# A change to a kernel

A Trainium2 kernel in Tile for eight cores. Each change is traced through the code before it is run; then its result is given, and at the end why.

## The inputs

From the reference program:

~~~python
kernel_name = 'mk_early_fusion_d1_tok_img1024_r4_c20d71'
~~~

The reference program's inputs, by name, type and shape, before any split over the cores:

~~~text
x: bfloat16 [64, 3, 112, 112]
txt: bfloat16 [64, 32, 256]
L0_tok_W1: bfloat16 [768, 256]
L0_tok_b1: bfloat16 [256]
L0_tok_W2: bfloat16 [256, 256]
L0_tok_b2: bfloat16 [256]
L0_attn_w_attn: bfloat16 [768, 256]
L0_attn_w_proj: bfloat16 [256, 256]
L0_ffn_ln1_w: bfloat16 [256]
L0_ffn_ln1_b: bfloat16 [256]
L0_ffn_ln2_w: bfloat16 [256]
L0_ffn_ln2_b: bfloat16 [256]
L0_ffn_attn_gate_w: bfloat16 [256, 8]
L0_ffn_q_w: bfloat16 [8, 256, 128]
L0_ffn_q_b: bfloat16 [8, 128]
L0_ffn_k_w: bfloat16 [256, 128]
L0_ffn_k_b: bfloat16 [128]
L0_ffn_v_w: bfloat16 [256, 128]
L0_ffn_v_b: bfloat16 [128]
L0_ffn_o_w: bfloat16 [8, 128, 256]
L0_ffn_o_b: bfloat16 [8, 256]
L0_ffn_rel_table: bfloat16 [129, 128]
L0_ffn_ff_gate_w: bfloat16 [256, 16]
L0_ffn_ff_w1: bfloat16 [16, 256, 128]
L0_ffn_ff_b1: bfloat16 [16, 128]
L0_ffn_ff_w2: bfloat16 [16, 128, 256]
L0_ffn_ff_b2: bfloat16 [16, 256]
~~~

## The kernel

This version passes the check below.

~~~python
from contextlib import nullcontext
import concourse.bass as bass
import concourse.tile as tile
from concourse import bass_isa, mybir
from concourse.masks import make_identity
BF = mybir.dt.bfloat16
F32 = mybir.dt.float32
AF = mybir.ActivationFunctionType
ALU = mybir.AluOpType
AX = mybir.AxisListType
NI = 8
T = 81
NT = NI * T
D = 256
P = 108
NTILE = NT // P
EPS = 1e-5
SHIFT = 56.0
RC_LO, RC_HI = 1e-36, 1e33
NPE = (5, 10)
ACT_E = (6, 8, 10, 12, 14)
EORD = tuple(range(16))
LAG = 2
PEG = (0, 1, 2, 3)
AHEAD = {("consts", 1): -200}
GRP = (((0, 3),), ((0, 2), (2, 1)))
def input_shard_spec():
    return {
        "x": (("core_a", "core_b", "hbm"), None, None, None),
        "txt": (("core_a", "core_b", "hbm"), None, None),
    }
def kernel(tc: tile.TileContext, ins: dict, outs: list) -> None:
    nc = tc.nc
    out = outs[0]
    W = {k: v for k, v in ins.items()}
    with (
        tc.tile_pool(name="const", bufs=1) as cp,
        tc.tile_pool(name="work", bufs=2) as wp,
        tc.tile_pool(name="psa", bufs=1, space=bass.MemoryType.PSUM) as ppa,
        tc.tile_pool(name="ps2", bufs=2, space=bass.MemoryType.PSUM) as pp2,
        tc.tile_pool(name="ps1", bufs=2, space=bass.MemoryType.PSUM) as pp1,
    ):
        ecm = tc.tile_pool(name="early", bufs=1)
        ep = ecm.__enter__()
        def ps_acc():
            return ppa.tile([128, 1024], F32, name="acc")
        def ps_up():
            return pp2.tile([128, 512], F32, name="up")
        half_now = [1]
        def ps_one(shape, dt=F32):
            return pp1.tile(shape, dt, name="one%d" % half_now[0])
        xs = ep.tile([112, 3, 8, 112], BF, name="xs")
        xap = ins["x"][:, :, :, :].rearrange("b c (gq py) w -> b gq c (py w)", py=8)
        for c in range(3):
            nc.sync.dma_start(out=xs[:, c].rearrange("p a w -> p (a w)"), in_=xap[:, :, c, :])
        nc.scalar.preload_act_table_set("natural_log_exp_and_others")
        w1 = ep.tile([128, 6, D], BF, name="w1")
        nc.sync.dma_start(out=w1[:], in_=W["L0_tok_W1"][:, :].rearrange("(kc p) d -> p kc d", p=128))
        warm = ep.tile([128, 512], BF, name="warm")
        nc.vector.memset(warm[:], 0.0)
        ident = cp.tile([128, 128], BF, name="ident")
        make_identity(nc, ident[:])
        wps = ps_one([128, 512])
        c01 = cp.tile([T, 4, T], BF, name="c01")
        nc.gpsimd.memset(c01[:], 1.0)
        nc.gpsimd.affine_select(out=c01[:], in_=c01[:], pattern=[[0, 4], [1, T]], compare_op=ALU.is_ge, fill=0.0, base=0, channel_multiplier=-1)
        mneg = cp.tile([128, 4, T], BF, name="mneg")
        nc.gpsimd.memset(mneg[:], 0.0)
        nc.gpsimd.affine_select(out=mneg[:T], in_=mneg[:T], pattern=[[0, 4], [1, T]], compare_op=ALU.is_ge, fill=-30000.0, base=0, channel_multiplier=-1)
        kk = ep.tile([T, 1], F32, name="kk")
        nc.gpsimd.iota(kk[:], pattern=[[0, 1]], base=1 - T, channel_multiplier=1, allow_small_or_imprecise_dtypes=True)
        wk = cp.tile([T, 16], F32, name="wk")
        for hd in range(16):
            nc.gpsimd.memset(wk[:, hd:hd + 1], 2.0 ** (-0.5 * (hd + 1)))
        nc.vector.tensor_scalar_mul(wk[:], wk[:], kk[:])
        for k in range(7):
            nc.tensor.matmul(wps[:], warm[:, 0:128], warm[:], start=True, stop=True)
        HORD = [8 * m + 2 * r + par for r in range(4) for m in range(2) for par in range(2)]
        last = nc.scalar.activation(wk[:], wk[:], AF.Exp)
        with tc.issue_after(last.ins):
            tsilu = nc.scalar.preload_act_table_set("silu_and_others")
        vrow = ep.tile([34, 128], BF, name="vrow")
        o = 0
        VOFF = {}
        for nm, n in (("L0_ffn_ln1_w", 2), ("L0_ffn_ln1_b", 2), ("L0_ffn_ln2_w", 2),
                      ("L0_ffn_ln2_b", 2), ("L0_ffn_q_b", 8), ("L0_ffn_k_b", 1), ("L0_ffn_v_b", 1), ("L0_ffn_ff_b1", 16)):
            VOFF[nm] = (o, n)
            o += n
        def load_vec(eng, nm):
            o, n = VOFF[nm]
            a = W[nm]
            eng.dma_start(out=vrow[o:o + n, :], in_=a[:, :] if len(a.shape) == 2 else a[:].rearrange("(n p) -> n p", p=128))
        b1row = ep.tile([2, 128], BF, name="b1row")
        nc.sync.dma_start(out=b1row[:], in_=W["L0_tok_b1"][:].rearrange("(n p) -> n p", p=128))
        w2 = ep.tile([128, 2, D], BF, name="w2")
        nc.sync.dma_start(out=w2[:], in_=W["L0_tok_W2"][:, :].rearrange("(kc p) d -> p kc d", p=128))
        txt = ep.tile([128, 2, D], BF, name="txt")
        nc.sync.dma_start(out=txt[:], in_=ins["txt"][:, :, :].rearrange("(a b) t d -> (b t) a d", a=2))
        b2 = ep.tile([128, D], BF, name="b2")
        nc.vector.memset(b2[:], 0.0)
        nc.sync.dma_start(out=b2[0:1, :], in_=W["L0_tok_b2"][:].rearrange("(o d) -> o d", o=1))
        wa = ep.tile([128, 6, D], BF, name="wa")
        nc.sync.dma_start(out=wa[:], in_=W["L0_attn_w_attn"][:, :].rearrange("(oc p) c -> p oc c", p=128))
        wpn = ep.tile([128, 2, D], BF, name="wpn")
        nc.sync.dma_start(out=wpn[:], in_=W["L0_attn_w_proj"][:, :].rearrange("(oc p) c -> p oc c", p=128))
        for nm in VOFF:
            load_vec(nc.gpsimd, nm)
        kw = cp.tile([128, 2, 128], BF, name="kw")
        nc.sync.dma_start(out=kw[:], in_=W["L0_ffn_k_w"][:, :].rearrange("(c p) h -> p c h", p=128))
        vw = cp.tile([128, 2, 128], BF, name="vw")
        nc.sync.dma_start(out=vw[:], in_=W["L0_ffn_v_w"][:, :].rearrange("(c p) h -> p c h", p=128))
        rt = ep.tile([128, 2, 128], BF, name="rt")
        nc.sync.dma_start(out=rt[:, 0, :], in_=W["L0_ffn_rel_table"][0:128, :])
        nc.sync.dma_start(out=rt[0:1, 1, :], in_=W["L0_ffn_rel_table"][128:129, :])
        agw = cp.tile([128, 2, 8], BF, name="agw")
        nc.sync.dma_start(out=agw[:], in_=W["L0_ffn_attn_gate_w"][:, :].rearrange("(c p) h -> p c h", p=128))
        qw = cp.tile([128, 8, 2, 128], BF, name="qw")
        nc.sync.dma_start(out=qw[:].rearrange("p e c h -> p (e c) h"), in_=W["L0_ffn_q_w"][:, :, :].rearrange("e (c p) h -> p (e c) h", p=128))
        ow = cp.tile([128, 8, D], BF, name="ow")
        nc.sync.dma_start(out=ow[:], in_=W["L0_ffn_o_w"][:, :, :].rearrange("e h d -> h e d"))
        ob = cp.tile([8, D], BF, name="ob")
        nc.sync.dma_start(out=ob[:], in_=W["L0_ffn_o_b"][:, :])
        fgw = cp.tile([128, 2, 16], BF, name="fgw")
        nc.sync.dma_start(out=fgw[:], in_=W["L0_ffn_ff_gate_w"][:, :].rearrange("(c p) h -> p c h", p=128))
        fb2 = cp.tile([16, D], BF, name="fb2")
        nc.sync.dma_start(out=fb2[:], in_=W["L0_ffn_ff_b2"][:, :])
        fw1 = cp.tile([128, 16, 2, 128], BF, name="fw1")
        nc.sync.dma_start(out=fw1[:].rearrange("p e c h -> p (e c) h"), in_=W["L0_ffn_ff_w1"][:, :, :].rearrange("e (c p) h -> p (e c) h", p=128))
        fw2 = cp.tile([128, 16, D], BF, name="fw2")
        nc.sync.dma_start(out=fw2[:], in_=W["L0_ffn_ff_w2"][:, :, :].rearrange("e h d -> h e d"))
        eps_t = cp.tile([128, 1], F32, name="eps_t")
        nc.vector.memset(eps_t[:], EPS)
        eps2_t = cp.tile([128, 1], F32, name="eps2_t")
        nc.vector.memset(eps2_t[:], EPS * EPS)
        shift_t = cp.tile([128, 1], F32, name="shift_t")
        nc.vector.memset(shift_t[:], -SHIFT)
        ones = cp.tile([128, 1], BF, name="ones")
        nc.vector.memset(ones[:], 1.0)
        pm = cp.tile([128, 2], F32, name="pm")
        nc.vector.reduce_sum(
            pm[:].rearrange("p (a o) -> p a o", o=1),
            ident[:].rearrange("p (b a r) -> p a b r", a=2, r=16), axis=AX.XY)
        Sel = ep.tile([128, 4 * T], BF, name="Sel")
        nc.vector.memset(Sel[:], 0.0)
        for i in range(4):
            nc.vector.tensor_copy(Sel[32 * i:32 * i + 32, i * T + 49:(i + 1) * T], ident[32 * i:32 * i + 32, 32 * i:32 * i + 32])
        imask = ep.tile([128, 4, T], BF, name="imask")
        nc.vector.memset(imask[:], 0.0)
        nc.vector.memset(imask[0:1, :, 0:49], 1.0)
        nc.vector.tensor_scalar_mul(pm[:], pm[:], 0.25)
        pT = ep.tile([128, 3, 784], BF, name="pT")
        xr = ep.tile([112, 3, 7, 8, 16], BF, name="xr")
        for c in range(3):
            nc.vector.tensor_copy(xr[:, c], xs[:, c].rearrange("p py (gw px) -> p gw py px", gw=7))
            tp = (ps_up() if c < 2 else ps_acc())[:].bitcast(BF)[:, 0:784].rearrange("p (gw q) -> p gw q", q=112)
            for gw in range(7):
                nc.tensor.transpose(tp[:, gw, :], xr[:, c, gw, :, :].rearrange("p a b -> p (a b)"), ident[:112, :112])
            nc.vector.tensor_copy(pT[:, c], tp.rearrange("p gw q -> p (gw q)"))
        b1T = ep.tile([128, 2], F32, name="b1T")
        tp = ps_one([128, 2], BF)
        nc.tensor.transpose(tp[:], b1row[:], ident[:2, :2])
        nc.vector.tensor_copy(b1T[:], tp[:])
        sT = ep.tile([128, 2, NI, T], BF, name="sT")
        nc.gpsimd.memset(sT[:, :, :, 49:], 0.0)
        half_now[0] = 0
        tps = [ps_one([128, 392]), ps_one([128, 392])]
        half_now[0] = 1
        for kc in range(6):
            for dh in range(2):
                nc.tensor.matmul(tps[dh][:], w1[:, kc, dh * 128:(dh + 1) * 128],
                                 pT[:, kc // 2].rearrange("p (n f) -> p f n", f=2)[:, kc % 2], start=(kc == 0), stop=(kc == 5))
        for b in range(0, NI, 4):
            for dh in range(2):
                with tc.issue_after(tsilu.ins):
                    last = nc.scalar.activation(
                        sT[:, dh, b:b + 4, 0:49].rearrange("p b (gh gw) -> p b gh gw", gw=7),
                        tps[dh][:].rearrange("p (gw b gh) -> p b gh gw", gw=7, b=8)[:, b:b + 4],
                        AF.Silu, bias=b1T[:, dh:dh + 1],
                    )
        with tc.issue_after(last.ins):
            tload = nc.scalar.preload_act_table_set("natural_log_exp_and_others")
        vT = cp.tile([128, 34], F32, name="vT")
        tp = ps_one([128, 34], BF)
        nc.tensor.transpose(tp[:], vrow[:], ident[:34, :34])
        nc.vector.tensor_copy(vT[:], tp[:])
        def vec(nm, i=0):
            return vT[:, VOFF[nm][0] + i:VOFF[nm][0] + i + 1]
        waT = cp.tile([128, 2, 768], BF, name="waT")
        wpT = cp.tile([128, 2, D], BF, name="wpT")
        def weights(_):
            for c in range(2):
                tp = ps_one([128, 768], BF)
                for oc in range(6):
                    nc.tensor.transpose(tp[:, oc * 128:(oc + 1) * 128], wa[:, oc, c * 128:(c + 1) * 128], ident[:])
                nc.scalar.copy(waT[:, c, :], tp[:])
            yield
        def weights2(_):
            tp = ps_one([128, 2, D], BF)
            for c in range(2):
                for oc in range(2):
                    nc.tensor.transpose(tp[:, c, oc * 128:(oc + 1) * 128], wpn[:, oc, c * 128:(c + 1) * 128], ident[:])
            nc.vector.tensor_copy(wpT[:], tp[:])
            yield
        SC = 128.0 ** -0.5
        R = cp.tile([128, 161 + 47], BF, name="R")
        rbe = cp.tile([128, 2], F32, name="rbe")
        vb16 = cp.tile([128, 17], BF, name="vb16")
        nb1 = cp.tile([128, 16], F32, name="nb1")
        def prep(_):
            tp = ps_one([128, 2, 128], BF)
            nc.tensor.transpose(tp[:, 0, :], rt[:, 0, :], ident[:])
            nc.tensor.transpose(tp[:, 1, 0:1], rt[0:1, 1, :], ident[0:1, 0:1])
            nc.vector.tensor_scalar_mul(rbe[:, 0:1], tp[:, 0, 0:1], SC)
            nc.vector.tensor_scalar_mul(rbe[:, 1:2], tp[:, 1, 0:1], SC)
            nc.vector.tensor_scalar_mul(R[:, 16:144], tp[:, 0, :], SC)
            nc.gpsimd.tensor_copy(R[:, 0:16], rbe[:, 0:1].to_broadcast([128, 16]))
            nc.gpsimd.tensor_copy(R[:, 144:208], rbe[:, 1:2].to_broadcast([128, 64]))
            o1 = VOFF["L0_ffn_ff_b1"][0]
            nc.gpsimd.tensor_copy(vb16[:, 0:16], vT[:, o1:o1 + 16])
            nc.gpsimd.tensor_copy(vb16[:, 16:17], vec("L0_ffn_v_b"))
            for e in ACT_E:
                nc.gpsimd.memset(vb16[:, e:e + 1], 0.0)
            nc.gpsimd.tensor_scalar_mul(nb1[:], vT[:, o1:o1 + 16], -1.0)
            yield
        Cm = cp.tile([8, D], BF, name="Cm")
        C2 = cp.tile([16, D], BF, name="C2")
        def consts(_):
            ps = ps_one([128, 2, 24])
            for dc in range(2):
                dsl = slice(dc * 128, (dc + 1) * 128)
                for e in range(8):
                    nc.tensor.matmul(ps[:, dc, e:e + 1], ow[:, e, dsl], vb16[:, 16:17], start=True, stop=True)
                for e in range(16):
                    nc.tensor.matmul(ps[:, dc, 8 + e:9 + e], fw2[:, e, dsl], vb16[:, e:e + 1], start=True, stop=True)
            cs = wp.tile([128, 2, 24], BF, name="cs", bufs=1)
            nc.vector.tensor_copy(cs[:], ps[:])
            yield
            for n, o, dst, add in ((8, 0, Cm, ob), (16, 8, C2, fb2)):
                tp = ps_one([n, 2, 128], BF)
                for dc in range(2):
                    nc.tensor.transpose(tp[:, dc, :], cs[:, dc, o:o + n], ident[:])
                nc.vector.tensor_tensor(dst[:], tp[:].rearrange("p a b -> p (a b)"), add[:], ALU.add)
            yield
        sTf = sT[:].rearrange("p c b t -> p c (b t)")
        h = cp.tile([P, NTILE, D], F32, name="h")
        h1 = cp.tile([P, NTILE, D], F32, name="h1")
        xT = cp.tile([128, 2, NT], BF, name="xT")
        Qm = cp.tile([128, 2, 2, NT], BF, name="Qm")
        kT = cp.tile([128, 2, NT], BF, name="kT")
        Vx = cp.tile([T, NI, 16, 17], BF, name="Vx")
        nc.gpsimd.tensor_copy(Vx[:, :, :, 16], wk[:].rearrange("p (o h) -> p o h", o=1).to_broadcast([T, NI, 16]))
        yT = cp.tile([128, 2, NT], BF, name="yT")
        x1T = cp.tile([128, 2, NT], BF, name="x1T")
        qT = cp.tile([128, 8, NT], BF, name="qT")
        k2T = cp.tile([128, 2, 372], BF, name="k2T")
        nc.gpsimd.memset(k2T[:, :, 324:], 0.0)
        V2 = cp.tile([128, NI, 128], BF, name="V2")
        PT2s = [cp.tile([128, 32 * T + 47], BF, name="PT2%d" % a) for a in range(2)]
        fbfs = [cp.tile([128, 32], BF, name="fbf%d" % a) for a in range(2)]
        G2s = [cp.tile([128, 3, 16], BF, name="G2%d" % a) for a in range(2)]
        for t in (V2, *PT2s, *fbfs, *G2s):
            nc.gpsimd.memset(t[64:128], 0.0)
        PTall = [[cp.tile([T, 16 * T + 47], BF, name="PT%d%d" % (a, k)) for k in range(3)] for a in range(2)]
        for t in PTall[0] + PTall[1]:
            nc.gpsimd.memset(t[:, 16 * T:], 0.0)
        for t in PT2s:
            nc.gpsimd.memset(t[0:64, 32 * T:], 0.0)
        ctT = cp.tile([128, 8, NT], BF, name="ctT")
        gT = cp.tile([8, NT], BF, name="gT")
        x2 = cp.tile([P, NTILE, D], F32, name="x2")
        hx = cp.tile([P, NTILE, D], F32, name="hx")
        x2T = cp.tile([128, 2, NT], BF, name="x2T")
        g2T = cp.tile([16, NT], BF, name="g2T")
        fins = {0: cp.tile([P, 3 * D], BF, name="fin0"), 3: cp.tile([P, 2 * D + 2], BF, name="fin3"), 5: cp.tile([P, D], BF, name="fin5")}
        nc.gpsimd.memset(fins[3][:, 2 * D:], 0.0)
        def bcast(dst, row):
            nc.sync.dma_start(out=dst, in_=row.to_broadcast([128, row.shape[1]]))
        class Norm:
            def __init__(self, ha, nm, sc=1.0, bias=None):
                self.nm, self.sc, self.bias = nm, sc, bias or eps_t
                self.mv = wp.tile([P, 3, 2], F32, name="mv" + nm)
                self.rs = wp.tile([P, 3], F32, name="rs" + nm)
            def tile(self, jj, src):
                st = wp.tile([P, 6], F32, name="st" + self.nm)
                nc.vector.bn_stats(st[:], src)
                nc.vector.bn_aggr(self.mv[:, jj, :], st[:])
                rsqrt(self.rs[:, jj:jj + 1], self.mv[:, jj, 1:2], self.nm, self.sc, self.bias)
        def rsqrt(dst, var, nm, sc=1.0, bias=None):
            ln = wp.tile([P, dst.shape[1]], F32, name="ln" + nm)
            nc.scalar.activation(ln[:], var, AF.Ln, bias=(bias or eps_t)[:P, :], scale=sc)
            nc.scalar.activation(dst, ln[:], AF.Exp, scale=-0.5)
        def to_T(srct, ha, norm, dstT, w=None, b=None, nm=""):
            tp = ps_one([128, 2, 324], BF)
            for jj in range(3):
                xb = wp.tile([P, D], BF, name="xb")
                nc.vector.tensor_scalar(xb[:], srct[:, ha * 3 + jj, :], norm.mv[:, jj, 0:1], norm.rs[:, jj:jj + 1], ALU.subtract, ALU.mult)
                for c in range(2):
                    nc.tensor.transpose(tp[:, c, jj * P:(jj + 1) * P], xb[:, c * 128:(c + 1) * 128], ident[:P, :P])
            sl = slice(ha * 324, (ha + 1) * 324)
            if w is None:
                nc.vector.tensor_copy(dstT[:, :, sl], tp[:])
            else:
                nc.vector.tensor_scalar(dstT[:, 0, sl], tp[:, 0, :], vec(w, 0), vec(b, 0), ALU.mult, ALU.add)
                nc.scalar.activation(dstT[:, 1, sl], tp[:, 1, :], AF.Identity, bias=vec(b, 1), scale=vec(w, 1))
        norms = {}
        def tok_out(ha):
            norms[ha] = Norm(ha, "a")
            for jj in range(3):
                j = ha * 3 + jj
                ps = ps_one([P, D])
                tl = slice(jj * P, (jj + 1) * P)
                nc.tensor.matmul(ps[:], Sel[:, tl], txt[:, ha, :], start=True, stop=False)
                nc.tensor.matmul(ps[:], imask[:].rearrange("o i t -> o (i t)")[:, tl], b2[:], start=False, stop=False)
                for c in range(2):
                    nc.tensor.matmul(ps[:], sTf[:, c, j * P:(j + 1) * P], w2[:, c, :], start=False, stop=(c == 1))
                nc.scalar.copy(h[:, j, :], ps[:])
                norms[ha].tile(jj, ps[:])
                yield
        def attn_qkv(ha):
            to_T(h, ha, norms[ha], xT)
            yield
            sl = slice(ha * 324, (ha + 1) * 324)
            for m in range(2):
                ps = ps_one([128, 324])
                for c in range(2):
                    nc.tensor.matmul(ps[:], waT[:, c, m * 128:(m + 1) * 128], xT[:, c, sl], start=(c == 0), stop=(c == 1))
                nc.scalar.activation(Qm[:, m, 0, sl], ps[:], AF.Copy, scale=pm[:, 0:1])
                nc.vector.tensor_scalar_mul(Qm[:, m, 1, sl], ps[:], pm[:, 1:2])
                ps = ps_up()[:, 0:324] if ha == 0 else ps_one([128, 324])[:]
                for c in range(2):
                    nc.tensor.matmul(ps, waT[:, c, 256 + m * 128:256 + (m + 1) * 128], xT[:, c, sl], start=(c == 0), stop=(c == 1))
                nc.vector.tensor_copy(kT[:, m, sl], ps)
                yield
        def attn_core(ha, safe=False):
            PTs = {}
            def mask_s(S, r):
                if r in PEG:
                    nc.tensor.matmul(S, ident[:], mneg[:].rearrange("p a q -> p (a q)"), start=True, stop=False, skip_group_check=True)
            def mask(PT, r):
                if r in PEG:
                    return
                P4 = PT[:, r * 324:(r + 1) * 324]
                if r == 0:
                    nc.vector.tensor_tensor(P4, P4, c01[:].rearrange("p a q -> p (a q)"), ALU.mult)
                else:
                    P4 = P4.rearrange("p (a q) -> p a q", a=4)
                    nc.gpsimd.affine_select(out=P4, in_=P4, pattern=[[0, 4], [1, T]], compare_op=ALU.is_ge, fill=0.0, base=0, channel_multiplier=-1)
            def exp_bias(r, S, PT):
                for b in range(4):
                    hd = HORD[r * 4 + b]
                    nc.vector.scalar_tensor_tensor(Sf[:, b * T:(b + 1) * T], distm[:], 2.0 ** (-0.5 * (hd + 1)), S[:, b * T:(b + 1) * T],
                                                   ALU.mult, ALU.add)
                exp_safe(PT[:, r * 324:(r + 1) * 324], 324)
            def scores(ii):
                s0 = (ha * 4 + ii) * T
                PT = PTs[ii] = PTall[ha][ii % 3]
                Ss = {2: ps_up(), 3: ps_up()}
                for r in (2, 3):
                    mask_s(Ss[r][:, 0:324], r)
                for m in range(2):
                    for r in (2, 3):
                        nc.tensor.matmul(Ss[r][:T, m * 162:(m + 1) * 162], kT[32 * r:32 * r + 32, m, s0:s0 + T],
                                         Qm[32 * r:32 * r + 32, m, :, s0:s0 + T], start=r not in PEG, stop=r not in PEG or m == 1,
                                         skip_group_check=True)
                for r in (2, 3):
                    if safe:
                        exp_bias(r, Ss[r][:T, 0:324], PT)
                        continue
                    nc.scalar.activation(PT[:, r * 324:(r + 1) * 324], Ss[r][:T, 0:324], AF.Exp)
                    mask(PT, r)
                S2 = ps_acc()
                for r in range(2):
                    mask_s(S2[:, 512 * r:512 * r + 324], r)
                for m in range(2):
                    for r in range(2):
                        o = 512 * r + 162 * m
                        nc.tensor.matmul(S2[:T, o:o + 162], kT[32 * r:32 * r + 32, m, s0:s0 + T],
                                         Qm[32 * r:32 * r + 32, m, :, s0:s0 + T], start=r not in PEG, stop=r not in PEG or m == 1,
                                         skip_group_check=True)
                if safe:
                    for r in range(2):
                        exp_bias(r, S2[:T, 512 * r:512 * r + 324], PT)
                else:
                    nc.scalar.activation(PT[:, 0:648].rearrange("p (a b) -> p a b", a=2),
                                         S2[:T, :].rearrange("p (a b) -> p a b", a=2)[:, :, 0:324], AF.Exp)
                    for r in range(2):
                        mask(PT, r)
            yb = wp.tile([T, 4, 16, 16], BF, name="yb")
            def values(ii):
                i = ha * 4 + ii
                PT = PTs[ii]
                yps = ps_one([128, 16, 17])
                for idx, hd in enumerate(HORD):
                    nc.tensor.matmul(yps[:, hd, :], PT[:, idx * T:idx * T + 128], Vx[:, i, hd, :], start=True, stop=True)
                rc = rcA[:, i, :]
                nc.vector.reciprocal(rc, yps[:T, :, 16])
                nc.vector.tensor_tensor(yb[:, ii], yps[:T, :, 0:16], rc.rearrange("p (a o) -> p a o", o=1).to_broadcast([T, 16, 16]), ALU.mult)
            def vproj(i2):
                ps = ps_one([128, 2, D])
                i0 = ha * 4 + i2 * 2
                for ii in range(2):
                    for c in range(2):
                        nc.tensor.matmul(ps[:T, ii, :], xT[:, c, (i0 + ii) * T:(i0 + ii + 1) * T], waT[:, c, 512:768], start=(c == 0), stop=(c == 1))
                pv = ps[:T].rearrange("p i (hh d) -> p i hh d", d=16)
                if safe:
                    nc.scalar.copy(Vx[:, i0:i0 + 2, :, 0:16], pv)
                    nc.vector.memset(Vx[:, i0:i0 + 2, :, 16:17], 1.0)
                else:
                    nc.vector.tensor_tensor(Vx[:, i0:i0 + 2, :, 0:16], pv,
                                            wk[:].rearrange("p (o h e) -> p o h e", o=1, e=1).to_broadcast([T, 2, 16, 16]), ALU.mult)
            scores(0)
            yield
            for ii in range(4):
                if ii < 3:
                    scores(ii + 1)
                    yield
                if ii < 2:
                    vproj(ii)
                    yield
                values(ii)
                yield
            tp = ps_one([128, 2, 4, 82], BF)
            for ii in range(4):
                for c in range(2):
                    nc.tensor.transpose(tp[:, c, ii, 0:T], yb[:, ii].rearrange("p a b -> p (a b)")[:, c * 128:(c + 1) * 128], ident[:T, :T])
            sl = slice(ha * 324, (ha + 1) * 324)
            nc.scalar.copy(yT[:, :, sl].rearrange("p c (i t) -> p c i t", t=T), tp[:, :, :, 0:T])
            norms[ha] = Norm(ha, "b", 1.0 + EPS, eps2_t)
            for jj in range(3):
                j = ha * 3 + jj
                ps = ps_one([P, D])
                for c in range(2):
                    nc.tensor.matmul(ps[:], yT[:, c, j * P:(j + 1) * P], wpT[:, c, :], start=(c == 0), stop=(c == 1))
                nc.vector.tensor_tensor(h1[:, j, :], ps[:], h[:, j, :], ALU.add)
                norms[ha].tile(jj, h1[:, j, :])
            yield
        def topk_gates(lg, n, a, E_, G, nm):
            m8 = wp.tile([n, a, 8], F32, name="m8" + nm)
            for k in range(a):
                nc.vector.max(out=m8[:, k, :], in_=lg[:, k, :])
            d = wp.tile([n, a, E_], F32, name="d" + nm)
            nc.vector.tensor_tensor(d[:], lg, m8[:, :, 0:1].to_broadcast([n, a, E_]), ALU.subtract)
            nc.scalar.activation(d[:], d[:], AF.Exp)
            mk = wp.tile([n, a, E_], F32, name="mk" + nm)
            nc.vector.tensor_tensor(mk[:], lg, m8[:, :, 1:2].to_broadcast([n, a, E_]), ALU.is_ge)
            nc.vector.tensor_tensor(mk[:], mk[:], d[:], ALU.mult)
            s = wp.tile([n, a], F32, name="s" + nm)
            nc.vector.reduce_sum(s[:], mk[:], axis=AX.X)
            nc.vector.reciprocal(s[:], s[:])
            nc.vector.tensor_tensor(G, mk[:], s[:].rearrange("p (a o) -> p a o", o=1).to_broadcast([n, a, E_]), ALU.mult)
        Gs = {}
        def moa_qkv(ha):
            mv = norms[ha].mv
            to_T(h1, ha, norms[ha], x1T, "L0_ffn_ln1_w", "L0_ffn_ln1_b")
            r1 = wp.tile([P, 3], F32, name="r1")
            rsqrt(r1[:], mv[:, :, 1], "b1")
            for jj in range(3):
                j = ha * 3 + jj
                nc.gpsimd.tensor_scalar(x2[:, j, :], h1[:, j, :], mv[:, jj, 0:1], r1[:, jj:jj + 1], ALU.subtract, ALU.mult)
            yield
            sl = slice(ha * 324, (ha + 1) * 324)
            ps = ps_one([128, 324])
            for c in range(2):
                nc.tensor.matmul(ps[:], kw[:, c, :], x1T[:, c, sl], start=(c == 0), stop=(c == 1))
            km = wp.tile([128, 4], F32, name="km")
            nc.vector.reduce_sum(km[:], ps[:].rearrange("p (i t) -> p i t", t=T), axis=AX.X)
            nc.vector.tensor_scalar_mul(km[:], km[:], -SC / T)
            nc.vector.scalar_tensor_tensor(k2T[:, ha, 0:324].rearrange("p (i t) -> p i t", t=T), ps[:].rearrange("p (i t) -> p i t", t=T), SC,
                                           km[:].rearrange("p (i o) -> p i o", o=1).to_broadcast([128, 4, T]), ALU.mult, ALU.add)
            yield
            for e in range(8):
                ps = ps_one([128, 324])
                for c in range(2):
                    nc.tensor.matmul(ps[:], qw[:, e, c, :], x1T[:, c, sl], start=(c == 0), stop=(c == 1))
                if e % 4 != 1:
                    nc.scalar.activation(qT[:, e, sl], ps[:], AF.Identity, bias=vec("L0_ffn_q_b", e))
                else:
                    nc.vector.tensor_scalar_add(qT[:, e, sl], ps[:], vec("L0_ffn_q_b", e))
                if e % 2:
                    yield
            lg = ps_one([128, 4, 8])
            for ii in range(4):
                i = ha * 4 + ii
                for c in range(2):
                    nc.tensor.matmul(lg[:T, ii, :], x1T[:, c, i * T:(i + 1) * T], agw[:, c, :], start=(c == 0), stop=(c == 1))
            G = Gs[ha] = wp.tile([T, 4, 8], F32, name="G")
            topk_gates(lg[:T], T, 4, 8, G[:], "g1")
            ps = ps_one([128, 4, 128])
            for ii in range(4):
                i = ha * 4 + ii
                for c in range(2):
                    nc.tensor.matmul(ps[:T, ii, :], x1T[:, c, i * T:(i + 1) * T], vw[:, c, :], start=(c == 0), stop=(c == 1))
            nc.scalar.copy(V2[:T, ha * 4:ha * 4 + 4, :], ps[:T])
            yield
        QB = [(0, 14), (14, 14), (28, 14), (42, 13), (55, 13), (68, 13)]
        def moa_core(ha, safe=False):
            G = Gs[ha]
            PT2 = PT2s[ha]
            qv = qT[:].rearrange("p e (i t) -> p e i t", t=T)
            sl = slice(ha * 324, (ha + 1) * 324)
            for q0, nb in QB:
                S = ps_one([128, 512])
                Sv = S[:, 0:32 * nb].rearrange("p (i e q) -> p i e q", i=4, e=8)
                for ii in range(4):
                    i = ha * 4 + ii
                    nc.tensor.matmul(Sv[:, ii], k2T[:, ha, ii * T:ii * T + 128], qv[:, :, i, q0:q0 + nb],
                                     start=(ii == 0), stop=False, skip_group_check=True)
                for q in range(nb):
                    st = 80 - (q0 + q)
                    nc.tensor.matmul(Sv[:, :, :, q], R[:, st:st + 128],
                                     qv[:, :, ha * 4:ha * 4 + 4, q0 + q].rearrange("p e i -> p i e"),
                                     start=False, stop=(q == nb - 1), skip_group_check=True)
                PTv = PT2[:T, 0:32 * T].rearrange("p (g q) -> p g q", q=T)[:, :, q0:q0 + nb]
                if safe:
                    nc.vector.tensor_copy(Sf[:, 0:32 * nb], S[:T, 0:32 * nb])
                    exp_safe(PTv, 32 * nb, lambda a: a.rearrange("p (g q) -> p g q", q=nb))
                else:
                    nc.scalar.activation(PTv, S[:T, 0:32 * nb].rearrange("p (g q) -> p g q", q=nb), AF.Exp, bias=shift_t[:T, :])
                yield
            sm = ps_one([128, 32])
            for j in range(32):
                nc.tensor.matmul(sm[:, j:j + 1], PT2[:, j * T:j * T + 128], ones[:], start=True, stop=True)
            nc.vector.reciprocal(rcB[:, ha, :], sm[:T, :])
            fbf = fbfs[ha]
            nc.vector.tensor_tensor(fbf[:T], rcB[:, ha, :], G[:].rearrange("p a e -> p (a e)"), ALU.mult)
            Gb = wp.tile([T, 4, 8], BF, name="Gb")
            nc.vector.tensor_copy(Gb[:], G[:])
            gtp = ps_one([8, 4, 82], BF)
            for ii in range(4):
                nc.tensor.transpose(gtp[:, ii, 0:T], Gb[:, ii, :], ident[:T, :T])
            nc.vector.tensor_copy(gT[:, sl].rearrange("p (i t) -> p i t", t=T), gtp[:, :, 0:T])
            yield
            for ii in range(4):
                i = ha * 4 + ii
                for g in range(2):
                    cx = ps_one([128, 324])
                    nc.tensor.matmul(cx[:], V2[:, i, :], PT2[:, (ii * 8 + g * 4) * T:(ii * 8 + g * 4 + 4) * T], start=True, stop=True)
                    fb = ps_up()
                    for b in range(4):
                        nc.tensor.matmul(fb[:, b * T:(b + 1) * T], fbf[:, ii * 8 + g * 4 + b:ii * 8 + g * 4 + b + 1].to_broadcast([128, 128]),
                                         ident[:, :T], start=True, stop=True)
                    fs = wp.tile([128, 324], BF, name="fs")
                    nc.scalar.copy(fs[:], fb[:, 0:324])
                    nc.vector.tensor_tensor(
                        ctT[:, g * 4:g * 4 + 4, i * T:(i + 1) * T],
                        cx[:].rearrange("p (e q) -> p e q", e=4),
                        fs[:].rearrange("p (e q) -> p e q", e=4), ALU.mult)
                yield
            norms[ha] = Norm(ha, "c")
            for jj in range(3):
                j = ha * 3 + jj
                ps = ps_one([P, D])
                tsl = slice(j * P, (j + 1) * P)
                nc.tensor.matmul(ps[:], gT[:, tsl], Cm[:], start=True, stop=False)
                for e in range(8):
                    nc.tensor.matmul(ps[:], ctT[:, e, tsl], ow[:, e, :], start=False, stop=(e == 7))
                nc.vector.tensor_tensor(x2[:, j, :], ps[:], x2[:, j, :], ALU.add)
                norms[ha].tile(jj, x2[:, j, :])
                nc.gpsimd.tensor_tensor(hx[:, j, :], x2[:, j, :], h1[:, j, :], ALU.add)
                yield
        def exp_safe(dst, n, view=lambda a: a):
            nc.gpsimd.partition_all_reduce(Mx[:, 0:n], Sf[:, 0:n], T, bass_isa.ReduceOp.max)
            nc.vector.tensor_tensor(Sf[:, 0:n], Sf[:, 0:n], Mx[:, 0:n], ALU.subtract)
            nc.vector.tensor_scalar_max(Sf[:, 0:n], Sf[:, 0:n], -150.0)
            nc.scalar.activation(dst, view(Sf[:, 0:n]), AF.Exp)
        gbcs = {}
        gbps = {}
        rows = [nc.dram_tensor("row%d" % a, [1, 16 * 324], BF)[:, :] for a in range(2)]
        def moe_gate(ha):
            to_T(x2, ha, norms[ha], x2T, "L0_ffn_ln2_w", "L0_ffn_ln2_b")
            sl = slice(ha * 324, (ha + 1) * 324)
            lg = ps_one([P, 3, 16])
            for jj in range(3):
                j = ha * 3 + jj
                for c in range(2):
                    nc.tensor.matmul(lg[:, jj, :], x2T[:, c, j * P:(j + 1) * P], fgw[:, c, :], start=(c == 0), stop=(c == 1))
            G2 = G2s[ha]
            topk_gates(lg[:], P, 3, 16, G2[:P], "g2")
            gtp = ps_one([16, 324], BF)
            for jj in range(3):
                nc.tensor.transpose(gtp[:, jj * P:(jj + 1) * P], G2[:P, jj, :], ident[:P, :P])
            nc.vector.tensor_copy(g2T[:, sl], gtp[:])
            grow = rows[ha]
            nc.sync.dma_start(out=grow, in_=g2T[:, sl])
            gbc = gbcs[ha] = wp.tile([128, 11, 324], BF, name="gbc")
            for e0, e1 in ((5, 8), (8, 12), (12, 16)) if ha == 0 else ((10, 16),):
                bcast(gbc[:, e0 - NPE[ha]:e1 - NPE[ha], :].rearrange("p e t -> p (e t)"), grow[:, e0 * 324:e1 * 324])
            for e in range(NPE[ha]):
                gb = ps_one([128, 324])
                for jj in range(3):
                    nc.tensor.matmul(gb[:, jj * P:(jj + 1) * P], G2[:, jj, e:e + 1].to_broadcast([128, 128]), ident[:, :P],
                                     start=True, stop=True)
                gp = gbps[ha, e] = wp.tile([128, 324], BF, name="gbp%d" % e, bufs=2 if e < 5 else 1)
                nc.scalar.copy(gp[:], gb[:])
            yield
        def moe(ha):
            gbc = gbcs[ha]
            banks = (0, -1)
            for t0, nt in GRP[ha]:
                acc = ps_acc() if ha == 0 else pp1.tile([128, 512], F32, name="one1")
                def av(jj):
                    return acc[:P, jj * D:(jj + 1) * D]
                h0, s0 = t0 * P, ha * 324 + t0 * P
                n = nt * P
                hTs = {}
                def up(e):
                    k = e % len(banks)
                    ps = (ps_up() if banks[k] < 0 else pp1.tile([128, 512], F32, name="one%d" % banks[k]))[:, 0:n]
                    for c in range(2):
                        nc.tensor.matmul(ps, fw1[:, e, c, :], x2T[:, c, s0:s0 + n], start=(c == 0), stop=(c == 1))
                    gate = gbps[ha, e][:, h0:h0 + n] if e < NPE[ha] else gbc[:, e - NPE[ha], h0:h0 + n]
                    hT = hTs[e] = wp.tile([128, 324], BF, name="hT", bufs=4)
                    if e in ACT_E:
                        hr = wp.tile([128, 324], BF, name="hr", bufs=4)
                        nc.scalar.activation(hr[:, 0:n], ps, AF.Relu, bias=vec("L0_ffn_ff_b1", e))
                        (nc.gpsimd if nt > 1 else nc.vector).tensor_tensor(hT[:, 0:n], hr[:, 0:n], gate, ALU.mult)
                    else:
                        nc.vector.scalar_tensor_tensor(hT[:, 0:n], ps, nb1[:, e:e + 1], gate, ALU.max, ALU.mult)
                def down(e):
                    for jj in range(nt):
                        nc.tensor.matmul(av(jj), hTs[e][:, jj * P:(jj + 1) * P], fw2[:, e, :], start=False, stop=(e == 15),
                                         skip_group_check=True)
                for jj in range(nt):
                    nc.tensor.matmul(av(jj), g2T[:, s0 + jj * P:s0 + (jj + 1) * P], C2[:], start=(jj % 2 == 0), stop=False,
                                     skip_group_check=True)
                for k in range(16 + LAG):
                    if k < 16:
                        up(EORD[k])
                    if k >= LAG:
                        down(EORD[k - LAG])
                    yield
                for jj in range(nt):
                    j = ha * 3 + t0 + jj
                    nc.vector.tensor_tensor(fins[ha * 3 + t0][:, jj * D:(jj + 1) * D], av(jj), hx[:, j, :], ALU.add)
                send((ha * 3 + t0, nt))
                yield
        flags = []
        ets = {}
        def check_sums():
            ok = wp.tile([T, 192], F32, name="ok")
            nc.vector.tensor_scalar(ok[:], rcs[:], RC_LO, None, ALU.is_gt)
            nc.vector.scalar_tensor_tensor(ok[:], rcs[:], RC_HI, ok[:], ALU.is_lt, ALU.mult)
            mn = wp.tile([T, 1], F32, name="mn")
            nc.vector.tensor_reduce(mn[:], ok[:], axis=AX.X, op=ALU.min)
            fl = fins[3][:, 2 * D:2 * D + 1]
            nc.vector.tensor_scalar(fl[:T], mn[:], -1.0, 1.0, ALU.mult, ALU.add)
        def global_flag():
            et = ets[3]
            sm = cp.tile([P, 1], F32, name="fsm")
            nc.vector.tensor_reduce(sm[:], et[:, :, 2 * D], axis=AX.X, op=ALU.add)
            smb = cp.tile([P, 1], BF, name="fsmb")
            nc.vector.tensor_copy(smb[:], sm[:])
            ps = ps_up()
            nc.tensor.matmul(ps[0:1, 0:1], smb[:], ones[:P, :], start=True, stop=True)
            fi = cp.tile([1, 1], mybir.dt.int32, name="fi")
            nc.vector.tensor_copy(fi[:], ps[0:1, 0:1])
            return nc.values_load(fi[:], min_val=0, max_val=8 * P)
        def send(*pieces):
            for j0, nj in pieces:
                if j0 not in ets:
                    ets[j0] = lp.tile([P, 8, fins[j0].shape[1]], BF, name="every%d" % j0)
            with tc.collective(replica_groups=[list(range(8))], shared_outs=[ets[j0][:] for j0, _ in pieces], sems=len(pieces)) as cc:
                for (j0, _), recv in zip(pieces, cc.sems):
                    cc.remote_dma_broadcast_einops(ets[j0][:], fins[j0][:], remote_sem=recv, repeat="R p f -> S p R f")
                for (j0, _), recv in zip(pieces, cc.sems):
                    cc.wait_inc(recv, 16, acquire=[ets[j0][:]])
            ov = out[:, :, :].rearrange("b t d -> (b t) d").rearrange("(r j p) d -> p r j d", r=8, p=P)
            for j0, nj in pieces:
                for jj in range(nj):
                    nc.sync.dma_start(out=ov[:, :, j0 + jj, :], in_=ets[j0][:, :, jj * D:(jj + 1) * D])
        def steps(fn, ha, **kw):
            g = fn(ha, **kw)
            done = False
            while not done:
                ahead = AHEAD.get((fn.__name__, ha), 0)
                with nc.named_scope("%s%d" % (fn.__name__, ha)), tc.high_priority(ahead) if ahead else nullcontext():
                    half_now[0] = ha
                    try:
                        next(g)
                    except StopIteration:
                        done = True
                if not done:
                    yield
        def run(*gens):
            gens = list(gens)
            while gens:
                for g in list(gens):
                    try:
                        next(g)
                    except StopIteration:
                        gens.remove(g)
        def seq(*pairs):
            for fn, ha in pairs:
                yield from steps(fn, ha)
        def later(n, g):
            for _ in range(n):
                yield
            yield from g
        rcs = cp.tile([T, 192], F32, name="rcs")
        rcA = rcs[:, 0:128].rearrange("p (i h) -> p i h", h=16)
        rcB = rcs[:, 128:192].rearrange("p (a h) -> p a h", h=32)
        run(seq((tok_out, 0), (weights, 1), (tok_out, 1), (weights2, 1)))
        half = (attn_core, moa_qkv, moa_core, moe_gate)
        run(seq(*[(f, 0) for f in (attn_qkv,) + half]), later(3, seq(*[(f, 1) for f in (attn_qkv, prep, consts) + half])))
        ecm.__exit__(None, None, None)
        lcm = tc.tile_pool(name="late", bufs=1, reuse_waits="tile")
        lp = lcm.__enter__()
        check_sums()
        run(steps(moe, 0), later(15, steps(moe, 1)))
        bad = global_flag()
        with tc.If(bad > 0):
            scr = wp.tile([128, 11, 324], BF, name="gbc")[:].rearrange("p e t -> p (e t)").bitcast(F32)[:T]
            Sf, Mx = scr[:, 0:512], scr[:, 512:1024]
            distm = cp.tile([T, T], F32, name="distm")
            nc.gpsimd.iota(distm[:], pattern=[[-1, T]], base=0, channel_multiplier=1, allow_small_or_imprecise_dtypes=True)
            nc.gpsimd.affine_select(out=distm[:], in_=distm[:], pattern=[[1, T]], compare_op=ALU.is_ge, fill=-1e30, base=0, channel_multiplier=-1)
            for ha in range(2):
                run(steps(attn_core, ha, safe=True))
                run(steps(moa_qkv, ha))
                run(steps(moa_core, ha, safe=True))
                run(steps(moe_gate, ha))
                run(steps(moe, ha))
        lcm.__exit__(None, None, None)
~~~

## The check

Each version is built for the chip and then run in the instruction-level simulator with its race detector on. The run must end, and the outputs must be finite and agree with the reference within bounds. A version can fail by a data race, a semaphore race, a deadlock, NaN or inf, wrong values, a read of memory that it has not written, or a refusal by the build. The simulator fills memory that was never written with NaN and refuses most reads of bytes that still belong to an earlier tile. Tile gives a tile its slot at its first write; tiles of one tag take their slots in the order in which the code first writes them, while other ready work may be reordered; a deadlock over slots is found when the kernel is built. The race detector takes semaphore waits and drains, with what follows from them, as order. Queue order serves between TensorE's matmuls and transposes, except in the row-tile case below; on another engine it does not order a compute instruction's write after an earlier compute instruction's read, whatever the distance. It also counts as data races, when nothing orders them, two engines on one PSUM bank and 32-partition quadrant, reads included; two matmuls from different row tiles of one tiling mode into one bank and quadrant; and two Pool instructions in which different Q7 cores both read or both write the same 16 partitions, the cores being counted from each operand's start partition. A wait on an engine's compute instruction covers its earlier compute instructions. Most reads of SBUF or PSUM bytes last written under another tensor's name are refused, padding included.

## Change 1, to the kernel above

~~~diff
--- before.py
+++ after.py
@@ -56,7 +56,7 @@
         nc.scalar.preload_act_table_set("natural_log_exp_and_others")
         w1 = ep.tile([128, 6, D], BF, name="w1")
         nc.sync.dma_start(out=w1[:], in_=W["L0_tok_W1"][:, :].rearrange("(kc p) d -> p kc d", p=128))
-        warm = ep.tile([128, 512], BF, name="warm")
+        warm = cp.tile([128, 512], BF, name="warm")
         nc.vector.memset(warm[:], 0.0)
         ident = cp.tile([128, 128], BF, name="ident")
         make_identity(nc, ident[:])
@@ -390,6 +390,8 @@
                 i = ha * 4 + ii
                 PT = PTs[ii]
                 yps = ps_one([128, 16, 17])
+                for _ in range(2):
+                    nc.tensor.matmul(yps[:].rearrange("p a b -> p (a b)"), ident[:], warm[:, 0:272], start=True, stop=True)
                 for idx, hd in enumerate(HORD):
                     nc.tensor.matmul(yps[:, hd, :], PT[:, idx * T:idx * T + 128], Vx[:, i, hd, :], start=True, stop=True)
                 rc = rcA[:, i, :]
~~~

### Trace

1. Hunk 1 moves `warm` ([128, 512] BF, 1024 bytes per partition) from pool `ep` ("early") to `cp` ("const"), tag "warm", bufs=1. Hunk 2 adds, in `values(ii)` of `attn_core`, two matmuls into `yps` (tag "one0" or "one1", [128, 16, 17] F32, 272 columns, 1088 bytes, one bank), with stationary `ident` and moving `warm[:, 0:272]`, both start and stop set.

2. Lifetime of `warm`: does the new read come after its pool closes? `values` runs inside the second `run(...)`, before `ecm.__exit__`, and again with `safe=True` in the `tc.If` after it. The second use would be a read of a released early tile had the tile stayed in `ep`. With `cp`, open to the end of the kernel, the bytes stay under the name `warm`. `nc.vector.memset(warm[:], 0.0)` writes all 512 columns before either read.

3. Space: `const` grows by 1024 bytes and `early` shrinks by 1024. While early is open the sum is unchanged. After `ecm.__exit__`, `late` takes its place: `every0` is 8*768*2 = 12288 bytes, `every3` 8*514*2 = 8224, `every5` 8*256*2 = 4096, together 24608. Early holds `xs` 3*8*112*2 = 5376, `w1` 3072, `wa` 3072, `pT` 4704, `xr` 5376, `sT` 2*648*2 = 2592, and `w2`, `txt`, `wpn` at 1024 each: 27264 already. `b2` 512, `rt` 512, `Sel` 648, `imask` 648 and `vrow` 256 bring it to 29840. So late still fits in the region early left, and the peak does not rise from the move. `distm` in `cp` is unchanged.

4. Operand legality: is `yps[:].rearrange("p a b -> p (a b)")` contiguous? The shape is [128,16,17], so the merge is a flat 272. The output needs ≤512 fp32 columns. `ident` is [128,128] BF, K=128, M=128; `warm[:, 0:272]` is [128,272] BF. Dtypes match, the start partition is 0, and the output spans 128 partitions inside one bank. The earlier warm-up matmuls use the same operand kinds.

5. Values: does ident times zero stay in the sum? Each added matmul has start=True, so it overwrites 272 columns with 0 and sets bits. The next matmul, `nc.tensor.matmul(yps[:, hd, :], PT[...], Vx[:, i, hd, :], start=True, stop=True)`, has first_mm: it clears the bank's bits and overwrites its own 17 columns. The 16 heads in `HORD` are 8m+2r+par with r 0..3, m 0..1, par 0..1, which gives every number 0..15 once. All 272 columns are overwritten by final data, none accumulates. 0 times ident is finite, so no NaN arises.

6. Row tiles and PSUM order: do the added matmuls and the value matmuls use different row tiles in one bank? The value matmuls contract over T=81 partitions (`PT` is [T, ...], `Vx` [T, ...]), the added ones over 128. Both start at partition 0. A tile of K=81 needs more than 64 rows, so it takes the full 128-row tile; K=128 does as well. The Trainium skill places the conflict at different row tiles of one tiling mode, and it states that matmuls start and complete in program order, so PSUM writes land in issue order. This WAW is closed by the tensor queue.

7. Slot handling: the first write to `yps` is now an added matmul. Does this change tag order? The tag "one%d" has bufs=2, and the first write stays within `values`, in the same place in code order, before `tp` or the next `ps_one`. The release hangs on all accessors, the last being `reciprocal` and `tensor_tensor`, unchanged. The added matmuls depend only on `ident`, `warm` and the slot, so they can start before `PT` is ready and hold the slot earlier. Could that deadlock? The value matmuls need `PT`, produced by scores in tags "up" and "acc", and `Vx`, written by `vproj(ii)` from the same "one" tag. For ii=0, `vproj(0)` is first written before `values(0)`. For ii=2, `Vx[:, i]` came from `vproj(1)`, earlier still. Half 0 uses "one0" and half 1 "one1" in `attn_core`, and with this order a held slot of `yps` never waits on a later tile of its own tag. The cross-half `Ss`/`S2` allocations do not read `yps`.

8. Reads: `reciprocal(rc, yps[:T, :, 16])` runs on Vector and waits for the tensor instructions on `yps`; in-order completion covers the added ones as well. Bank overlap by another engine is fenced by the slot release before the first matmul.

9. Other readers of `warm`: the seven `wps` matmuls read only. No later writer exists, so no write-after-read arises.

10. Weighing: the riskiest new access is the overwrite of `yps` by zeros, closed by start=True on all sixteen value matmuls and tensor queue order. The late read of `warm` is closed by its move to `cp`. No failing step appears; the forecast is a pass.

Verdict before the run: it passes the check (chance of passing: 93 in 100).

### Result

The version passed the check.

## Why change 1 passed

A near version deadlocked:

~~~text
concourse.bass_interp.DeadlockException: Deadlock detected!
Core 0, ins I-2071, BassTilePoolBoundary (release boundary of pool early) from kernel.py::707 deadlocked waiting for instruction I-3880, InstMatmult from kernel.py::394 to complete in instruction I-2071
Core 0, ins I-2071, BassTilePoolBoundary (release boundary of pool early) from kernel.py::707 deadlocked waiting for instruction I-2849, InstMatmult from kernel.py::394 to complete in instruction I-2071
Core 0, ins I-2071, BassTilePoolBoundary (release boundary of pool early) fr
~~~

From that version to this one:

~~~diff
--- before.py
+++ after.py
@@ -57,5 +57,5 @@
         w1 = ep.tile([128, 6, D], BF, name="w1")
         nc.sync.dma_start(out=w1[:], in_=W["L0_tok_W1"][:, :].rearrange("(kc p) d -> p kc d", p=128))
-        warm = ep.tile([128, 512], BF, name="warm")
+        warm = cp.tile([128, 512], BF, name="warm")
         nc.vector.memset(warm[:], 0.0)
         ident = cp.tile([128, 128], BF, name="ident")
~~~

The place most easily broken is the lifetime of `warm`. `attn_core` is run in two places, for both halves in each: in the main `run(...)`, and with `safe=True` inside `tc.If(bad > 0)`, after `ecm.__exit__(None, None, None)` has ended pool "early". Both build the added matmuls, whose moving operand is `warm[:, 0:272]`. The line `warm = cp.tile([128, 512], BF, name="warm")` puts those bytes in "const", which is never closed before the end, so no boundary of "early" has to wait for them.

In the near version the same tile came from `ep`. The message shows "release boundary of pool early" waiting for matmuls in kernel.py, I-3880 and I-2849 among them. The pool's release waits for every accessor of its tiles, and some of those matmuls are built after the boundary in program order. Counted on from the second hunk, line 394 is the added matmul and line 707 is `ecm.__exit__(None, None, None)`. The main run's calls of `values` all stand before that line, and the only calls after it are the ones under the If. The boundary therefore waits for matmuls under the If, and the If waits for `bad`, which `global_flag` reads from `ets[3]`, a tile of "late", the pool that takes early's place. The rule comes from the message together with Tile's release depending on all accessors.

The values survive because each `nc.tensor.matmul(yps[:, hd, :], ..., start=True, stop=True)` overwrites its 17 columns, 16 × 17 = 272, after the zeros.

On a chip. No chip run of this version is shown, and a pass in the simulator leaves that open.

The trace in hindsight. The forecast was right. Step 2 decided it: it saw the second call of `values` after the early pool closes and named `cp` as what protects it. It called the danger "a read of a released early tile"; the near version's run shows a deadlock at the release boundary instead. Step 7's "Half 0 uses "one0" and half 1 "one1"" stands for the tiles that `attn_core` takes through `ps_one`: `steps` sets `half_now[0] = ha` before every step, in the main run and in the fallback. Step 3's listed sizes recount: 27264, then 29840, against 24608 for late. Steps 4 to 6 and 8 to 9 hold against the code. The pass settles the doubt on slots in step 7, since a deadlock over slots is found when the kernel is built, and the one on row tiles in step 6 for the checker.

To carry over. When a change adds a read of a tile from a pool that is closed midway, list every place the reading function is called, fallback branches included, and check that the tile's pool outlives the last.
